# A change to a kernel

A Trainium2 kernel in raw Bass. Each change is traced through the code before it is run; then its result is given, and at the end why.

## The kernel

This version passes the check below. Lines that stand in the diff are not repeated here, as marked.

~~~python
from contextlib import ExitStack
import concourse.bass as bass
from concourse import mybir
F32 = mybir.dt.float32
F32R = mybir.dt.float32r
I32 = mybir.dt.int32
ALU = mybir.AluOpType
ACT = mybir.ActivationFunctionType
B, F, D = 512, 27, 128
DENSE, H1, H2 = 16, 512, 256
P = 128
STRIP = 32
# ... lines 13 to 38 stand in the diff
SLOTS = max(N_GATHERED)
AT_ID = [sum(N_GATHERED[:i]) for i in range(len(TILES))]
PER_BANK = BANK // P
GROUPS = [[range(g, min(g + PER_BANK, ng)) for g in range(0, ng, PER_BANK)] for ng in N_GATHERED]
TURN_BANKS = 2
K_STEPS = (F - 1) // 2
PAIRS = F * K_STEPS
BLOCKS = -(-(PAIRS + DENSE) // P)
PAIRS_IN = [min(P, PAIRS - c * P) for c in range(BLOCKS)]
K_IN = [min(P, PAIRS + DENSE - c * P) for c in range(BLOCKS)]
# ... lines 49 to 90 stand in the diff
        n = min(len(UNITS), used + MARK_BUFS)
# ... lines 92 to 98 stand in the diff
    with ctx:
        def sb(name, shape, dt=F32):
            return ctx.enter_context(nc.sbuf_tensor(name, shape, dt))
        def pb(name, shape):
            return ctx.enter_context(nc.psum_tensor(name, shape, F32))
        def sem(name):
            return ctx.enter_context(nc.semaphore(name))
        ids_sb = sb("ids_sb", [P, sum(N_GATHERED)], I32)
# ... lines 107 to 120 stand in the diff
        pairs = sb("pairs", [P, F, K_STEPS])
        pairs_flat = pairs[:, :, :].rearrange("p a k -> p (a k)")
        zT = sb("zT", [P, BLOCKS, B])
        w1_sb = sb("w1_sb", [P, BLOCKS, H1])
        w2_sb = sb("w2_sb", [P, M1, H2])
        small_sb = sb("small_sb", [P, M1 + M2 + M2])
        b1_sb, b2_sb, w3_sb = small_sb[:, 0:M1], small_sb[:, M1:M1 + M2], small_sb[:, M1 + M2:]
        h1T = sb("h1T", [P, M1, P])
        h2T = sb("h2T", [P, M2, P])
        y_sb = sb("y_sb", [1, B])
        ident = sb("ident", [P, P])
        turn_ps = pb("turn_ps", [P, TURN_BANKS, BANK])
        ids_ps = pb("ids_ps", [P, 2, BANK])
        gram_ps = pb("gram_ps", [P, STRIP, STRIP])
# ... lines 135 to 140 stand in the diff
        small_in = sem("small_in")
        dense_in = sem("dense_in")
        ident_zero = sem("ident_zero")
        ident_ready = sem("ident_ready")
        row_no_made = sem("row_no_made")
# ... lines 146 to 151 stand in the diff
        low_ready = sem("low_ready")
        spread = sem("spread")
        marked = sem("marked")
        marked_too = sem("marked_too")
        away_ready = sem("away_ready")
        marks_used = sem("marks_used")
        turned = sem("turned")
        taken = sem("taken")
        products = sem("products")
        regrouped = sem("regrouped")
        repeated = sem("repeated")
        early_ready = sem("early_ready")
        late_ready = sem("late_ready")
        paired = sem("paired")
        z_ready = sem("z_ready")
        l1_done = sem("l1_done")
        h1_ready = sem("h1_ready")
        l2_done = sem("l2_done")
        h2_ready = sem("h2_ready")
# ... lines 171 to 178 stand in the diff
            return turn_ps[:, e % (TURN_BANKS + 2 if e < FIRST_RING else TURN_BANKS), :]
        def mark_of(unit, c):
            n = JOBS[unit[0]][1]
            return marks[:, UNITS.index(unit) % MARK_BUFS, (c - unit[1]) * n:(c - unit[1] + 1) * n]
        def marks_of(unit):
            j, c0, c1 = unit
            return marks[:, UNITS.index(unit) % MARK_BUFS, 0:(c1 - c0) * JOBS[j][1]].rearrange(
                "p (c b) -> p c b", c=c1 - c0)
        def window(n, a0, a1):
            flat = gram[0:n, :, :].rearrange("p j i -> p (j i)")
            start = flat[:, (a0 + 1) * STRIP + a0:]
            return bass.AP(start.tensor, start.offset,
                           [list(start.ap[0]), [STRIP + 1, a1 - a0], [STRIP, K_STEPS]])
        block = ctx.enter_context(nc.Block())
        @block.sync
# ... lines 194 to 211 stand in the diff
        @block.gpsimd
        def _(pool):
            nc.gpsimd.memset(ident[:, :], 0.0).then_inc(ident_zero, 1)
# ... lines 215 to 222 stand in the diff
                for s in range(N_GATHERED[i]):
                    if i >= ROW_BUFS and s % PER_BANK == 0:
                        pool.wait_ge(turned, TURNS.index(("turn", i - ROW_BUFS, s // PER_BANK)) + 1)
                    nc.gpsimd.indirect_dma_start(
                        out=rows[0:n, i % ROW_BUFS, s, :], out_offset=None, in_=tables[PLACES[s]],
                        in_offset=bass.IndirectOffsetOnAxis(ap=ids_sb[0:n, AT_ID[i] + s:AT_ID[i] + s + 1], axis=0),
                    ).then_inc(row_in[i % ROW_BUFS][s], 16)
# ... lines 230 to 240 stand in the diff
                    if j >= 2:
                        pe.wait_ge(away_ready, j - 1)
                    nc.tensor.matmul(chain[:, j % 2, 0:n], pick[:, j, :], fids_r[:, b0:b0 + n],
                                     start=True, stop=True)
                if j >= 2:
                    pe.wait_ge(marked, through(BY_DVE, j - 2))
                nc.tensor.matmul(ids_ps[:, j % 2, 0:n], pick[:, j, :], fids_r[:, b0:b0 + n],
                                 start=True, stop=True).then_inc(spread, 1)
            def warm(times, bank):
                for _ in range(times):
                    nc.tensor.matmul(bank[:, 0:P], ident[:, :], ident[:, :], start=True, stop=True)
            pe.wait_ge(ident_ready, 1)
            warm(WARM_FIRST, turn_ps[:, 0, :])
            pe.wait_ge(fids_ready, 1)
            pe.wait_ge(pick_ready, 1)
            spread_ids(0)
            spread_ids(1)
            warm(WARM_SECOND, turn_ps[:, 0, :])
            pe.wait_ge(gram_cleared, 1)
# ... lines 260 to 273 stand in the diff
                        else:
                            pe.wait_ge(marked, BY_DVE.index(unit) + 1)
                        for c in range(c0, c1):
# ... lines 277 to 289 stand in the diff
                                                   rows[0:n, i % ROW_BUFS, s, :], ident[0:n, 0:n])
# ... lines 291 to 315 stand in the diff
                        last = nc.tensor.transpose(chain[0:PAIRS_IN[c], step[2], c * P:c * P + n],
                                                   pairs_flat[0:n, c * P:c * P + PAIRS_IN[c]],
                                                   ident[0:n, 0:n])
# ... lines 319 to 355 stand in the diff
                                                start=c == 0, stop=c == M2 - 1)
                    last.then_inc(l3_done, 1)
# ... lines 358 to 371 stand in the diff
                u = UNITS.index(unit)
                if c0 == 0:
# ... lines 374 to 393 stand in the diff
                        dve.wait_ge(late_ready, i)
                    nc.vector.transpose(gram[0:n, 0:F, :], gram_ps[0:n, :, 0:F].rearrange("p s j -> p j s"),
                                        ).then_inc(regrouped, 1)
                    dve.wait_ge(regrouped, i + 1)
                    if i >= 1:
                        dve.wait_ge(paired, 2 * i)
                    nc.vector.tensor_copy(pairs[0:n, 0:EARLY, :], window(n, 0, EARLY)).then_inc(early_ready, 1)
                elif kind == "pairs":
                    b0, n = TILES[i]
                    dve.wait_ge(paired, 2 * i + more[0] + 1)
                    for c in PART_BLOCKS[more[0]]:
                        last = nc.vector.tensor_copy(zT[0:PAIRS_IN[c], c, b0:b0 + n],
                                                     chain[0:PAIRS_IN[c], more[0], c * P:c * P + n])
# ... lines 407 to 436 stand in the diff
                for unit in units:
                    if unit[1] == 0 and unit[0] + 1 < len(JOBS):
# ... lines 439 to 445 stand in the diff
                                   ring_bank(step)[:, 0:n]).then_inc(taken, 1)
                elif kind == "turn":
                    b0, n = TILES[i]
                    group = GROUPS[i][step[2]]
                    turns += 1
                    act.wait_ge(turned, turns)
# ... lines 452 to 458 stand in the diff
                                   gram[0:n, 0:K_STEPS, K_STEPS:F]).then_inc(repeated, 1)
                    act.wait_ge(repeated, i + 1)
# ... lines 461 to 478 stand in the diff
                    nc.scalar.copy(y_sb[0:1, b0:b0 + n], chain[0:1, 0, 0:n]).then_inc(y_ready, 1)
def kernel(**inputs):
    import concourse.bacc as bacc
    import numpy as np
    from concourse.bass_utils import run_bass_kernel_spmd
    order = []
    for a in range(F):
        for k in range(1, K_STEPS + 1):
            low, high = sorted((PLACES[a], PLACES[(a + k) % F]))
            order.append(high * (high - 1) // 2 + low)
    order += range(PAIRS, PAIRS + DENSE)
    ids = np.asarray(inputs["ids"])
    w1 = np.asarray(inputs["W_top1"])
# ... lines 492 to 498 stand in the diff
        "small": np.concatenate([x.reshape(-1, P).T for x in (b1, b2, w3)], axis=1),
        "denseT": np.ascontiguousarray(np.asarray(inputs["dense_ctx"]).T),
    }
    nc = bacc.Bacc("TRN2", target_bir_lowering=False, num_devices=1)
    at = {n: nc.dram_tensor(n, a.shape, mybir.dt.from_np(a.dtype), kind="ExternalInput").ap()
          for n, a in arrays.items()}
    out = nc.dram_tensor("y", (1, B), F32, kind="ExternalOutput").ap()
    build(nc, at["ids"], at["found_ids"], [at[f"tbl_{f}"] for f in range(F)],
          at["w1"], at["w2"], at["small"], at["denseT"], out)
    result = run_bass_kernel_spmd(nc, [arrays], core_ids=[0])
    return result.results[0]["y"].reshape(B, 1)
~~~

## The check

Each version is built for the chip and then run in the instruction-level simulator with its race detector on. The run must end, and the outputs must be finite and agree with the reference within bounds. A version can fail by a data race, a semaphore race, a deadlock, NaN or inf, wrong values, a read of memory that it has not written, or a refusal by the build. The simulator fills memory that was never written with NaN and refuses most reads of bytes that still belong to an earlier tile.

## Change 1, to the kernel above

~~~diff
--- before.py
+++ after.py
@@ -13,26 +13,35 @@
 BANK = 512
 M1, M2 = H1 // P, H2 // P
 TILES = [(b, P) for b in range(0, B, P)]
-ROWS, ROWS_EACH = 1000, 8
-TP = ROWS // ROWS_EACH
+TP = 125
 TP_EVEN = TP // 16 * 16
-FOUND = [(1, 0), (2, 0), (8, 0), (12, 0), (15, 0), (17, 128), (18, 128), (22, 128), (23, 128), (25, 256)]
-JOBS = [(s0, B - s0) for _, s0 in FOUND]
+FOUND = [(1, 0, 8), (2, 0, 8), (8, 0, 8), (12, 0, 8), (15, 0, 8), (17, 0, 8),
+         (18, 128, 8), (22, 128, 8), (23, 128, 8), (25, 128, 8), (0, 128, 10), (3, 128, 10)]
+JOBS = [(s0, B - s0) for _, s0, _ in FOUND]
+CHUNKS = [c for _, _, c in FOUND]
+MOST = max(CHUNKS)
 NEEDED = [len([1 for s0, _ in JOBS if s0 <= b0]) for b0, _ in TILES]
 MARK_SIZE = 1024
 def chunks(n):
     return 1 << (MARK_SIZE // n).bit_length() - 1
-UNITS = [(j, c, c + chunks(n)) for j, (_, n) in enumerate(JOBS) for c in range(0, ROWS_EACH, chunks(n))]
+UNITS = [(j, c, c + chunks(n)) for j, (_, n) in enumerate(JOBS) for c in range(0, CHUNKS[j], chunks(n))]
+def units_of(j):
+    return [u for u in UNITS if u[0] == j]
+HALF = [units_of(j)[(len(units_of(j)) + 1) // 2][1] for j in range(len(JOBS))]
+def chunks_in(j, h):
+    return (0, HALF[j]) if h == 0 else (HALF[j], CHUNKS[j])
+def units_in(j, h):
+    return [u for u in units_of(j) if (u[1] >= HALF[j]) == bool(h)]
 HELPED = 4
-BY_ACT = [u for u in UNITS if u[0] < HELPED and u[2] == ROWS_EACH]
+BY_ACT = [u for u in UNITS if u[0] < HELPED and u[2] == CHUNKS[u[0]]]
 BY_DVE = [u for u in UNITS if u not in BY_ACT]
 MB = 8
 MARK_BUFS, RAW_BUFS, SPLIT_BUFS, ROW_BUFS = MB, 3, 3, 2
-def units_of(j):
-    return [u for u in UNITS if u[0] == j]
 def through(units, j):
     return len([u for u in units if u[0] <= j])
-PLACES = [f for f in range(F) if f not in [x for x, _ in FOUND]] + [f for f, _ in FOUND[::-1]]
+def highs(j, h):
+    return h + 1 if j == 0 else j + 2
+PLACES = [f for f in range(F) if f not in [x for x, _, _ in FOUND]] + [f for f, _, _ in FOUND[::-1]]
 def place_of(j):
     return F - 1 - j
 N_GATHERED = [F - n for n in NEEDED]
@@ -49,42 +58,43 @@
 DENSE_AT = PAIRS_IN[-1]
 PART_BLOCKS = [[0], list(range(1, BLOCKS))]
 EARLY = P // K_STEPS + 1
-WARM_ROWS = 6
-WARM = 5
-WARM_FIRST = 4
-WARM_SECOND = 5
+WARM_FIRST = 8
+WARM_SECOND = 6
+GRAM_PARTS = 4
 def steps():
     turns = [[("turn", i, g) for g in range(len(GROUPS[i]))] for i in range(len(TILES))]
+    halves = [("find", j, h) for j in range(NEEDED[0], len(JOBS)) for h in range(2)]
+    def gram(i, between):
+        out = []
+        for q in range(GRAM_PARTS):
+            out += [("gram", i, q)] + between[q]
+        return out
+    def l1(i):
+        return [("l1", i, m) for m in range(M1)]
+    def l2(i):
+        return [("l2", i, m) for m in range(M2)]
     order = []
-    first = NEEDED[0]
-    for j in range(first):
-        order += [("find", j), turns[0].pop(0)]
-    order += turns[0][:-1] + turns[0][-1:]
-    for i in range(len(TILES)):
-        t = turns[i + 1] if i + 1 < len(TILES) else []
-        lo, hi = NEEDED[i], NEEDED[min(i + 1, len(TILES) - 1)]
-        cut = [lo + (hi - lo) * x // 3 for x in range(4)]
-        f = [[("find", j) for j in range(cut[x], cut[x + 1])] for x in range(3)]
-        l2 = [("l2", i - 1)] if 0 < i < len(TILES) - 1 else []
-        l3 = [("l3", i - 1)] if i else []
-        if i + 1 < len(TILES):
-            order += [("gram", i, 0)] + t[:1] + [("gram", i, 1)] + l2 + f[0] + t[1:2] + l3
-        else:
-            order += [("gram", i, 0)] + l3 + [("gram", i, 1)]
-        if i + 1 == len(TILES):
-            order += [("warm", WARM)]
-        order += [("pairs", i, 0)] + t[2:3] + [("pairs", i, 1)] + f[1]
-        if i + 2 < len(TILES):
-            order += t[3:4] + f[2] + t[4:] + [("l1", i)]
-        else:
-            order += [("l1", i)] + t[3:4] + [("l2", i)] + t[4:]
-    order += [("l3", i)]
+    for j in range(NEEDED[0]):
+        order += [("find", j, 0), ("find", j, 1)] + turns[0][j:j + 1]
+    order += turns[0][NEEDED[0]:]
+    h, t = halves, turns[1]
+    order += gram(0, [h[0:1], h[1:2], h[2:3], h[3:4]])
+    order += t[0:1] + [("pairs", 0, 0), ("pairs", 0, 1)] + h[4:5] + l1(0) + h[5:6] + t[1:2] + h[6:9] + t[2:3] + h[9:]
+    order += t[3:]
+    t = turns[2]
+    order += gram(1, [[("l2", 0, 0)], [("l2", 0, 1)], t[0:1], t[1:2]])
+    order += [("l3", 0)] + t[2:3] + [("pairs", 1, 0), ("pairs", 1, 1)] + t[3:]
+    t = turns[3]
+    order += gram(2, [[x] for x in l1(1)])
+    order += t[0:1] + l2(1) + [("pairs", 2, 0), ("pairs", 2, 1)] + t[1:2] + [("l3", 1)] + t[2:3] + l1(2) + t[3:]
+    order += gram(3, [[("l2", 2, 0)], [("l2", 2, 1)], [("l3", 2)], []])
+    order += [("pairs", 3, 0), ("pairs", 3, 1)] + l1(3) + l2(3) + [("l3", 3)]
     return order
 STEPS = steps()
-RING = [s for s in STEPS if s[0] in ("find", "turn")]
+RING = [s for s in STEPS if s[0] == "turn" or s[0] == "find" and s[2] == 1]
 FIRST_RING = len([s for s in STEPS[:STEPS.index(("gram", 0, 0))] if s in RING])
-LAST_FIRST_TURN = ("turn", 0, len(GROUPS[0]) - 1)
 TURNS = [s for s in STEPS if s[0] == "turn"]
+CHAIN = [(s, 0 if s[0] == "l3" else s[2] % 2) for s in STEPS if s[0] in ("pairs", "l1", "l2", "l3")]
 def marks_order():
     made, used, before = 0, 0, []
     for s in STEPS:
@@ -92,7 +102,7 @@
         before.append(UNITS[made:n])
         made = max(made, n)
         if s[0] == "find":
-            used += len(units_of(s[1]))
+            used += len(units_in(s[1], s[2]))
     return before
 def build(nc, ids, found_ids, tables, w1, w2, small, denseT, out):
     ctx = ExitStack()
@@ -107,14 +117,14 @@
         rows = sb("rows", [P, ROW_BUFS, SLOTS, D])
         rowsT = sb("rowsT", [P, B * F])
         rowsT_f = rowsT[:, :].rearrange("p (b f) -> p f b", f=F)
-        raw = sb("raw", [TP, RAW_BUFS, ROWS_EACH * D])
-        high = sb("high", [TP, SPLIT_BUFS, ROWS_EACH * D], F32R)
-        low = sb("low", [TP, SPLIT_BUFS, ROWS_EACH * D], F32R)
+        raw = sb("raw", [TP, RAW_BUFS, MOST * D])
+        high = sb("high", [TP, SPLIT_BUFS, MOST * D], F32R)
+        low = sb("low", [TP, SPLIT_BUFS, MOST * D], F32R)
         fids = sb("fids", [len(FOUND), B], I32)
-        fids_r = sb("fids_r", [len(FOUND), B], F32R)
-        pick = sb("pick", [len(FOUND), len(FOUND), P], F32R)
-        row_no_i = sb("row_no_i", [P, ROWS_EACH], I32)
-        row_no = sb("row_no", [P, ROWS_EACH])
+        fids_r = sb("fids_r", [P, B], F32R)
+        pick = sb("pick", [P, len(FOUND), P], F32R)
+        row_no_i = {c: sb(f"row_no_i{c}", [P, c], I32) for c in sorted(set(CHUNKS))}
+        row_no = {c: sb(f"row_no{c}", [P, c]) for c in sorted(set(CHUNKS))}
         away = sb("away", [TP, MARK_SIZE])
         marks = sb("marks", [TP, MARK_BUFS, MARK_SIZE], F32R)
         gram = sb("gram", [P, F + K_STEPS, STRIP])
@@ -135,6 +145,7 @@
         chain = pb("chain", [P, 2, BANK])
         ids_in = sem("ids_in")
         fids_in = sem("fids_in")
+        first_half_in = [sem(f"first_half_in{h}") for h in range(2)]
         raw_in = [sem(f"raw_in{r}") for r in range(RAW_BUFS)]
         w1_in = sem("w1_in")
         w2_in = sem("w2_in")
@@ -146,6 +157,7 @@
         row_no_ready = sem("row_no_ready")
         gram_cleared = sem("gram_cleared")
         pick_ready = sem("pick_ready")
+        fids_cleared = sem("fids_cleared")
         fids_ready = sem("fids_ready")
         row_in = [[sem(f"row_in{r}_{s}") for s in range(SLOTS)] for r in range(ROW_BUFS)]
         high_ready = sem("high_ready")
@@ -171,8 +183,10 @@
         l3_done = sem("l3_done")
         y_ready = sem("y_ready")
         out_done = sem("out_done")
+        def ring_at(step):
+            return RING.index(step[:2] + (1,) if step[0] == "find" else step)
         def ring_bank(step):
-            e = RING.index(step)
+            e = ring_at(step)
             if e < FIRST_RING and e % (TURN_BANKS + 2) >= TURN_BANKS:
                 at = (e % (TURN_BANKS + 2) - TURN_BANKS) * STRIP // 2
                 return gram_ps[:, at:at + STRIP // 2, :].rearrange("p g j -> p (g j)")
@@ -194,18 +208,30 @@
         def _(sp):
             sp.dma_start(ids_sb[:, :], ids).then_inc(ids_in, 16)
             sp.dma_start(fids[:, :], found_ids).then_inc(fids_in, 16)
-            for k, (f, _) in enumerate(FOUND):
+            for k, (f, _, c) in enumerate(FOUND):
                 if k >= RAW_BUFS:
-                    sp.wait_ge(low_ready, k - RAW_BUFS + 1)
-                whole = tables[f].rearrange("(p r) d -> p (r d)", r=ROWS_EACH)
-                for p0, p1 in ((0, TP_EVEN), (TP_EVEN, TP)):
-                    sp.dma_start(raw[p0:p1, k % RAW_BUFS, :], whole[p0:p1, :]).then_inc(raw_in[k % RAW_BUFS], 16)
+                    sp.wait_ge(low_ready, 2 * (k - RAW_BUFS + 1))
+                whole = tables[f].rearrange("(p r) d -> p (r d)", r=c)
+                if k == 0:
+                    for h in range(2):
+                        d0, d1 = (x * D for x in chunks_in(k, h))
+                        sp.dma_start(raw[TP_EVEN:TP, k, d0:d1], whole[TP_EVEN:TP, d0:d1]).then_inc(first_half_in[h], 16)
+                else:
+                    for p0, p1 in ((0, TP_EVEN), (TP_EVEN, TP)):
+                        sp.dma_start(raw[p0:p1, k % RAW_BUFS, 0:c * D],
+                                     whole[p0:p1, :]).then_inc(raw_in[k % RAW_BUFS], 16)
                 if k == 1:
                     sp.dma_start(small_sb[:, :], small).then_inc(small_in, 16)
-            sp.dma_start(zT[DENSE_AT:DENSE_AT + DENSE, BLOCKS - 1, :], denseT).then_inc(dense_in, 16)
-            for c in range(BLOCKS):
-                sp.dma_start(w1_sb[0:K_IN[c], c, :], w1[c * P:c * P + K_IN[c], :]).then_inc(w1_in, 16)
-            sp.dma_start(w2_sb[:, :, :], w2.rearrange("(m p) n -> p m n", p=P)).then_inc(w2_in, 16)
+                if k == 4:
+                    sp.dma_start(zT[DENSE_AT:DENSE_AT + DENSE, BLOCKS - 1, :], denseT).then_inc(dense_in, 16)
+                if 4 <= k < 4 + BLOCKS:
+                    c = k - 4
+                    whole_16 = K_IN[c] // 16 * 16
+                    for p0, p1 in ((0, whole_16), (whole_16, K_IN[c])):
+                        if p1 > p0:
+                            sp.dma_start(w1_sb[p0:p1, c, :], w1[c * P + p0:c * P + p1, :]).then_inc(w1_in, 16)
+                if k == 4 + BLOCKS:
+                    sp.dma_start(w2_sb[:, :, :], w2.rearrange("(m p) n -> p m n", p=P)).then_inc(w2_in, 16)
             sp.wait_ge(y_ready, len(TILES))
             sp.dma_start(out, y_sb[:, :]).then_inc(out_done, 16)
             sp.wait_ge(out_done, 16)
@@ -215,8 +241,9 @@
             pool.wait_ge(ident_zero, 1)
             nc.gpsimd.affine_select(out=ident[:, :], in_=ident[:, :], compare_op=ALU.not_equal, fill=1.0,
                                     base=0, pattern=[[-1, P]], channel_multiplier=1).then_inc(ident_ready, 1)
-            nc.gpsimd.iota(row_no_i[:, :], pattern=[[1, ROWS_EACH]], base=0,
-                           channel_multiplier=ROWS_EACH).then_inc(row_no_made, 1)
+            for c in row_no_i:
+                nc.gpsimd.iota(row_no_i[c][:, :], pattern=[[1, c]], base=0,
+                               channel_multiplier=c).then_inc(row_no_made, 1)
             for i, (_, n) in enumerate(TILES):
                 if i == 0:
                     pool.wait_ge(ids_in, 16)
@@ -230,11 +257,25 @@
         @block.tensor
         def _(pe):
             def use_ring(step):
-                e = RING.index(step)
+                e = ring_at(step)
                 banks = TURN_BANKS + 2 if e < FIRST_RING else TURN_BANKS
                 if e >= banks:
                     pe.wait_ge(taken, e - banks + 1)
                 return ring_bank(step)
+            def chain_free(step):
+                at = [s for s, _ in CHAIN].index(step)
+                before = [s for s, bank in CHAIN[:at] if bank == CHAIN[at][1]]
+                if not before:
+                    return
+                kind, i, *part = before[-1]
+                if kind == "pairs":
+                    pe.wait_ge(z_ready, 2 * i + part[0] + 1)
+                elif kind == "l1":
+                    pe.wait_ge(h1_ready, M1 * i + part[0] + 1)
+                elif kind == "l2":
+                    pe.wait_ge(h2_ready, M2 * i + part[0] + 1)
+                else:
+                    pe.wait_ge(y_ready, i + 1)
             def spread_ids(j):
                 b0, n = JOBS[j]
                 if j < HELPED:
@@ -260,14 +301,15 @@
             in_ring = 0
             for step in STEPS:
                 kind, i = step[:2]
-                in_ring += kind in ("find", "turn")
+                in_ring += step in RING
                 if kind == "find":
                     _, n = JOBS[i]
-                    bank = use_ring(step)
-                    pe.wait_ge(low_ready, i + 1)
-                    for unit in units_of(i):
+                    half = step[2]
+                    bank = use_ring(step) if half == 0 else ring_bank(step)
+                    pe.wait_ge(low_ready, 2 * i + half + 1)
+                    for unit in units_in(i, half):
                         _, c0, c1 = unit
-                        if c1 == ROWS_EACH and i + 2 < len(JOBS):
+                        if c1 == CHUNKS[i] and i + 2 < len(JOBS):
                             spread_ids(i + 2)
                         if unit in BY_ACT:
                             pe.wait_ge(marked_too, BY_ACT.index(unit) + 1)
@@ -277,13 +319,11 @@
                             for part in (high, low):
                                 last = nc.tensor.matmul(
                                     bank[:, 0:n], part[:, i % SPLIT_BUFS, c * D:(c + 1) * D], mark_of(unit, c),
-                                    start=c == 0 and part is high, stop=c == ROWS_EACH - 1 and part is low)
+                                    start=c == 0 and part is high, stop=c == CHUNKS[i] - 1 and part is low)
                         last.then_inc(marks_used, 1)
                 elif kind == "turn":
                     n = TILES[i][1]
                     bank = use_ring(step)
-                    if step == LAST_FIRST_TURN:
-                        warm(WARM_ROWS, bank)
                     for m, s in enumerate(GROUPS[i][step[2]]):
                         pe.wait_ge(row_in[i % ROW_BUFS][s], 16 * (i // ROW_BUFS + 1))
                         last = nc.tensor.transpose(bank[:, m * n:(m + 1) * n],
@@ -291,25 +331,24 @@
                     last.then_inc(turned, 1)
                 elif kind == "gram":
                     b0, n = TILES[i]
-                    half = step[2]
-                    if half == 0:
+                    part = step[2]
+                    if part == 0:
                         pe.wait_ge(taken, in_ring)
                         if i >= 1:
                             pe.wait_ge(regrouped, i)
-                    for g in range(half * STRIP // 2, (half + 1) * STRIP // 2):
+                    for g in range(part * STRIP // GRAM_PARTS, (part + 1) * STRIP // GRAM_PARTS):
                         for s in range(n // STRIP):
                             at = (b0 + s * STRIP + g) * F
                             places = rowsT[:, at:at + F]
                             last = nc.tensor.matmul(gram_ps[s * STRIP:s * STRIP + F, g, 0:F], places, places,
                                                     start=True, stop=True)
-                    if half == 1:
+                    if part == GRAM_PARTS - 1:
                         last.then_inc(products, 1)
                 elif kind == "pairs":
                     n = TILES[i][1]
+                    chain_free(step)
                     if step[2] == 0:
                         pe.wait_ge(early_ready, i + 1)
-                        if i >= 1:
-                            pe.wait_ge(y_ready, i)
                     else:
                         pe.wait_ge(late_ready, i + 1)
                     for c in PART_BLOCKS[step[2]]:
@@ -319,37 +358,35 @@
                     last.then_inc(paired, 1)
                 elif kind == "l1":
                     b0, n = TILES[i]
-                    if i == 0:
-                        pe.wait_ge(w1_in, 16 * BLOCKS)
+                    m = step[2]
+                    if i == 0 and m == 0:
+                        pe.wait_ge(w1_in, 16 * (BLOCKS + 1))
                         pe.wait_ge(dense_in, 16)
-                    for m in range(M1):
-                        if m >= 2:
-                            pe.wait_ge(h1_ready, M1 * i + m - 1)
-                        for c in range(BLOCKS):
-                            if m == 0 and c < 2:
-                                pe.wait_ge(z_ready, 2 * i + c + 1)
-                            last = nc.tensor.matmul(chain[:, m % 2, m * P:m * P + n],
-                                                    w1_sb[0:K_IN[c], c, m * P:(m + 1) * P],
-                                                    zT[0:K_IN[c], c, b0:b0 + n],
-                                                    start=c == 0, stop=c == BLOCKS - 1)
-                        last.then_inc(l1_done, 1)
+                    chain_free(step)
+                    for c in range(BLOCKS):
+                        if m == 0 and c < 2:
+                            pe.wait_ge(z_ready, 2 * i + c + 1)
+                        last = nc.tensor.matmul(chain[:, m % 2, m * P:m * P + n],
+                                                w1_sb[0:K_IN[c], c, m * P:(m + 1) * P],
+                                                zT[0:K_IN[c], c, b0:b0 + n],
+                                                start=c == 0, stop=c == BLOCKS - 1)
+                    last.then_inc(l1_done, 1)
                 elif kind == "l2":
                     n = TILES[i][1]
-                    if i == 0:
+                    m = step[2]
+                    if i == 0 and m == 0:
                         pe.wait_ge(w2_in, 16)
-                    pe.wait_ge(h1_ready, M1 * i + M1 - 1)
-                    for m in range(M2):
-                        for c in range(M1):
-                            if m == 0 and c == M1 - 1:
-                                pe.wait_ge(h1_ready, M1 * i + M1)
-                            last = nc.tensor.matmul(chain[:, m % 2, m * P:m * P + n],
-                                                    w2_sb[:, c, m * P:(m + 1) * P], h1T[:, c, 0:n],
-                                                    start=c == 0, stop=c == M1 - 1)
-                        last.then_inc(l2_done, 1)
-                elif kind == "warm":
-                    warm(i, turn_ps[:, 0, :])
+                    chain_free(step)
+                    for c in range(M1):
+                        if m == 0:
+                            pe.wait_ge(h1_ready, M1 * i + c + 1)
+                        last = nc.tensor.matmul(chain[:, m % 2, m * P:m * P + n],
+                                                w2_sb[:, c, m * P:(m + 1) * P], h1T[:, c, 0:n],
+                                                start=c == 0, stop=c == M1 - 1)
+                    last.then_inc(l2_done, 1)
                 elif kind == "l3":
                     n = TILES[i][1]
+                    chain_free(step)
                     for c in range(M2):
                         pe.wait_ge(h2_ready, M2 * i + c + 1)
                         last = nc.tensor.matmul(chain[0:1, 0, 0:n], w3_sb[:, c:c + 1], h2T[:, c, 0:n],
@@ -358,14 +395,23 @@
         @block.vector
         def _(dve):
             nc.vector.memset(gram_ps[:, :, :], 0.0).then_inc(gram_cleared, 1)
+            nc.vector.memset(fids_r[:, :].bitcast(F32), 0.0).then_inc(fids_cleared, 1)
             dve.wait_ge(ident_ready, 1)
-            nc.vector.tensor_copy(pick[:, :, :], ident[0:len(FOUND), 0:len(FOUND)].rearrange("p (k o) -> p k o", o=1)
-                                  .to_broadcast([len(FOUND), len(FOUND), P])).then_inc(pick_ready, 1)
-            dve.wait_ge(row_no_made, 1)
-            nc.vector.tensor_copy(row_no[:, :], row_no_i[:, :]).then_inc(row_no_ready, 1)
+            nc.vector.tensor_copy(pick[:, :, :], ident[:, 0:len(FOUND)].rearrange("p (k o) -> p k o", o=1)
+                                  .to_broadcast([P, len(FOUND), P])).then_inc(pick_ready, 1)
+            dve.wait_ge(row_no_made, len(row_no))
+            for c in row_no:
+                nc.vector.tensor_copy(row_no[c][:, :], row_no_i[c][:, :]).then_inc(row_no_ready, 1)
+            dve.wait_ge(fids_cleared, 1)
             dve.wait_ge(fids_in, 16)
-            nc.vector.tensor_copy(fids_r[:, :], fids[:, :]).then_inc(fids_ready, 1)
-            dve.wait_ge(row_no_ready, 1)
+            nc.vector.tensor_copy(fids_r[0:len(FOUND), :], fids[:, :]).then_inc(fids_ready, 1)
+            dve.wait_ge(row_no_ready, len(row_no))
+            def subtract(j, h):
+                dve.wait_ge(high_ready, highs(j, h))
+                d0, d1 = (x * D for x in chunks_in(j, h))
+                nc.vector.tensor_tensor(low[:, j % SPLIT_BUFS, d0:d1], raw[:, j % RAW_BUFS, d0:d1],
+                                        high[:, j % SPLIT_BUFS, d0:d1].bitcast(F32),
+                                        ALU.subtract).then_inc(low_ready, 1)
             def mark(unit):
                 j, c0, c1 = unit
                 n = JOBS[j][1]
@@ -374,20 +420,17 @@
                     dve.wait_ge(spread, j + 1)
                 if u >= MARK_BUFS:
                     dve.wait_ge(marks_used, u - MARK_BUFS + 1)
-                which = row_no[0:TP, c0:c1].rearrange("p (c o) -> p c o", o=1)
+                which = row_no[CHUNKS[j]][0:TP, c0:c1].rearrange("p (c o) -> p c o", o=1)
                 index = ids_ps[0:TP, j % 2, 0:n].rearrange("p (o b) -> p o b", o=1)
                 nc.vector.tensor_tensor(marks_of(unit), index.to_broadcast([TP, c1 - c0, n]),
                                         which.to_broadcast([TP, c1 - c0, n]), ALU.is_equal).then_inc(marked, 1)
-                if c0 == 0:
-                    dve.wait_ge(high_ready, j + 1)
-                    nc.vector.tensor_tensor(low[:, j % SPLIT_BUFS, :], raw[:, j % RAW_BUFS, :],
-                                            high[:, j % SPLIT_BUFS, :].bitcast(F32),
-                                            ALU.subtract).then_inc(low_ready, 1)
+                if c0 in (0, HALF[j]):
+                    subtract(j, int(c0 != 0))
             for (kind, i, *more), units in zip(STEPS, marks_order()):
                 for unit in units:
                     if unit in BY_DVE:
                         mark(unit)
-                if kind == "gram" and more[0] == 1:
+                if kind == "gram" and more[0] == GRAM_PARTS - 1:
                     n = TILES[i][1]
                     dve.wait_ge(products, i + 1)
                     if i >= 1:
@@ -407,30 +450,41 @@
                     last.then_inc(z_ready, 1)
         @block.scalar
         def _(act):
+            first = tables[FOUND[0][0]].rearrange("(p r) d -> p (r d)", r=CHUNKS[0])
+            for h in range(2):
+                d0, d1 = (x * D for x in chunks_in(0, h))
+                act.dma_start(raw[0:TP_EVEN, 0, d0:d1], first[0:TP_EVEN, d0:d1]).then_inc(first_half_in[h], 16)
             def split(k):
-                act.wait_ge(raw_in[k % RAW_BUFS], 32 * (k // RAW_BUFS + 1))
+                if k >= RAW_BUFS:
+                    act.wait_ge(raw_in[k % RAW_BUFS], 32 * (k // RAW_BUFS + (k % RAW_BUFS > 0)))
+                else:
+                    act.wait_ge(raw_in[k], 32)
                 if k >= SPLIT_BUFS:
                     act.wait_ge(marks_used, through(UNITS, k - SPLIT_BUFS))
-                nc.scalar.copy(high[:, k % SPLIT_BUFS, :], raw[:, k % RAW_BUFS, :]).then_inc(high_ready, 1)
+                nc.scalar.copy(high[:, k % SPLIT_BUFS, 0:CHUNKS[k] * D],
+                               raw[:, k % RAW_BUFS, 0:CHUNKS[k] * D]).then_inc(high_ready, 1)
             def mark(unit):
                 j, c0, c1 = unit
                 n = JOBS[j][1]
                 u = UNITS.index(unit)
                 if j == 0:
-                    act.wait_ge(row_no_ready, 1)
+                    act.wait_ge(row_no_ready, len(row_no))
                 act.wait_ge(spread, j + 1)
                 if j >= 1:
                     act.wait_ge(marked_too, j)
                 for c in range(c0, c1):
                     last = nc.scalar.activation(away[:, (c - c0) * n:(c - c0 + 1) * n], chain[0:TP, j % 2, 0:n],
-                                                ACT.Abs, bias=row_no[0:TP, c:c + 1], scale=-1.0)
+                                                ACT.Abs, bias=row_no[CHUNKS[j]][0:TP, c:c + 1], scale=-1.0)
                 last.then_inc(away_ready, 1)
                 act.wait_ge(away_ready, j + 1)
                 if u >= MARK_BUFS:
                     act.wait_ge(marks_used, u - MARK_BUFS + 1)
                 nc.scalar.activation(marks[:, u % MARK_BUFS, 0:(c1 - c0) * n], away[:, 0:(c1 - c0) * n], ACT.Relu,
                                      bias=1.0, scale=-1.0).then_inc(marked_too, 1)
-            split(0)
+            for h in range(2):
+                act.wait_ge(first_half_in[h], 32)
+                d0, d1 = (x * D for x in chunks_in(0, h))
+                nc.scalar.copy(high[:, 0, d0:d1], raw[:, 0, d0:d1]).then_inc(high_ready, 1)
             turns = 0
             for step, units in zip(STEPS, marks_order()):
                 kind, i = step[:2]
@@ -439,7 +493,7 @@
                         split(unit[0] + 1)
                     if unit in BY_ACT:
                         mark(unit)
-                if kind == "find":
+                if kind == "find" and step[2] == 1:
                     b0, n = JOBS[i]
                     act.wait_ge(marks_used, through(UNITS, i))
                     nc.scalar.copy(rowsT_f[:, place_of(i), b0:b0 + n],
@@ -452,7 +506,7 @@
                     src = ring_bank(step)[:, 0:len(group) * n]
                     nc.scalar.copy(rowsT_f[:, group[0]:group[-1] + 1, b0:b0 + n],
                                    src.rearrange("p (f b) -> p f b", b=n)).then_inc(taken, 1)
-                elif kind == "gram" and step[2] == 1:
+                elif kind == "gram" and step[2] == GRAM_PARTS - 1:
                     n = TILES[i][1]
                     act.wait_ge(regrouped, i + 1)
                     nc.scalar.copy(gram[0:n, F:F + K_STEPS, K_STEPS:F],
@@ -461,18 +515,18 @@
                     nc.scalar.copy(pairs[0:n, EARLY:F, :], window(n, EARLY, F)).then_inc(late_ready, 1)
                 elif kind == "l1":
                     n = TILES[i][1]
-                    if i == 0:
+                    m = step[2]
+                    if i == 0 and m == 0:
                         act.wait_ge(small_in, 16)
-                    for m in range(M1):
-                        act.wait_ge(l1_done, M1 * i + m + 1)
-                        nc.scalar.activation(h1T[:, m, 0:n], chain[:, m % 2, m * P:m * P + n], ACT.Relu,
-                                             bias=b1_sb[:, m:m + 1]).then_inc(h1_ready, 1)
+                    act.wait_ge(l1_done, M1 * i + m + 1)
+                    nc.scalar.activation(h1T[:, m, 0:n], chain[:, m % 2, m * P:m * P + n], ACT.Relu,
+                                         bias=b1_sb[:, m:m + 1]).then_inc(h1_ready, 1)
                 elif kind == "l2":
                     n = TILES[i][1]
-                    for m in range(M2):
-                        act.wait_ge(l2_done, M2 * i + m + 1)
-                        nc.scalar.activation(h2T[:, m, 0:n], chain[:, m % 2, m * P:m * P + n], ACT.Relu,
-                                             bias=b2_sb[:, m:m + 1]).then_inc(h2_ready, 1)
+                    m = step[2]
+                    act.wait_ge(l2_done, M2 * i + m + 1)
+                    nc.scalar.activation(h2T[:, m, 0:n], chain[:, m % 2, m * P:m * P + n], ACT.Relu,
+                                         bias=b2_sb[:, m:m + 1]).then_inc(h2_ready, 1)
                 elif kind == "l3":
                     b0, n = TILES[i]
                     act.wait_ge(l3_done, i + 1)
@@ -492,7 +546,7 @@
     b1, b2, w3 = (np.asarray(inputs[n]) for n in ("b_top1", "b_top2", "W_top3"))
     arrays = {
         "ids": np.concatenate([ids[b0:b0 + n, PLACES[:ng]] for (b0, n), ng in zip(TILES, N_GATHERED)], axis=1),
-        "found_ids": np.ascontiguousarray(ids[:, [f for f, _ in FOUND]].T),
+        "found_ids": np.ascontiguousarray(ids[:, [f for f, _, _ in FOUND]].T),
         **{f"tbl_{f}": np.asarray(inputs[f"tbl_{f}"]) for f in range(F)},
         "w1": np.ascontiguousarray(w1[order]),
         "w2": np.asarray(inputs["W_top2"]),
~~~

### Trace

1. Hunks in order.
 - Constants: FOUND gains a chunk count, JOBS grows to 12, CHUNKS holds ten 8s and two 10s, UNITS is per job, and HALF and units_in are new.
 - STEPS: find is split into halves, gram into 4 parts, l1 and l2 per m. RING keeps only turns and second halves. CHAIN is new.
 - Buffers: raw, high and low widen to 10*128; fids_r and pick grow to 128 partitions; row_no becomes two tiles.
 - Semaphores: first_half_in[2] and fids_cleared are new; low_ready and high_ready counts change.
 - Sync, Pool, PE, DVE and ACT bodies follow those changes.

2. Tables. Is every FOUND table divisible? TP=125 needs 1000 rows for c=8 and 1250 for c=10. The sizes of tables 0 and 3 are not printed, so no verdict can rest on them; explicit counts of 10 for tables 0 and 3 look like 1250-row tables.

3. JOBS: j0..5 have n=512, j6..11 have s0=128, n=384. chunks(512): 1024//512=2, bit_length 2, 1<<1=2. chunks(384): 1024//384=2, also 2. CHUNKS 8 gives 4 units, 10 gives 5. UNITS total 40+10=50. HALF: 4 units give index 2, chunk 4; 5 units give index 3, chunk 6. NEEDED=[6,12,12,12]. N_GATHERED=[21,15,15,15]. GROUPS: 6 groups for tile 0 (five of 4, one of 1), then 4 groups (4,4,4,3).

4. STEPS. Six finds in tile 0 each take turns[0][j:j+1], and turns[0][6:] is empty. halves has 12 entries, for j=6..11. gram(0) takes h0..h3, then h4, h5, h6..8, h9.. cover all 12. t[0:1], t[1:2], t[2:3], t[3:] cover four turns in each later tile: gram(1) uses turns[2] groups 0 and 1, then 2 and 3; gram(2) is followed by turns[3] 0, 1, 2, 3. Every list is complete.

5. rowsT. gram(0) interleaves finds of j6 and j7, which write tiles 1..3 columns only (b0=128 on). Gram 0 needs taken >= in_ring. In_ring counts RING members before it, 6 finds+6 turns=12; FIRST_RING=12. Gram 1 requires all turns of tile 1 and jobs 6..11, all earlier in STEPS. This closes the operand order, since ACT handles ring steps in STEPS order and increments taken.

6. Ring banks. The first 12 entries use 4 banks, including gram_ps halves at e%4 of 2 and 3. Later entries use e%2 of turn_ps. At e=12, wait taken>=11, so entry 10 (bank 2) is done; bank 0 was last used by entry 8. e=13 waits taken>=12, entry 11 included; bank 1 was used by 9. Half 0 waits through use_ring and half 1 reuses the same ring_at. Between two halves in gram(0): half 0 of j6 (bank 0), gram part 1, half 1 of j6. No other bank 0 writer falls between. After h4 (j8 half 0) come l1(0), then h5; chain is separate. Accumulation with start on c==0 and stop on the last c remains open across matmuls in other banks, which the Trainium skill permits, since first_mm clears only its own bank. Warm writes turn_ps bank 0 only before the first find.

7. Chain versus spread. spread_ids(0..3) write chain[:, j%2, 0:n] for HELPED jobs, read by ACT's Abs. spread_ids(2) and (3) are issued in find(0), find(1). First chain use afterward is pairs(0,0), where chain_free returns at once with no before. Have Abs reads of j=2 and 3 ended? Find 3's last unit is BY_ACT, PE waits marked_too>=4, which follows away_ready. That closes it.

8. ids_ps: spread_ids(j) waits marked through BY_DVE j-2. For HELPED jobs the last unit is read from chain, so ids_ps is read only by DVE. spread_ids(i+2) occurs inside unit c1==CHUNKS[i] before its mark wait; DVE has marked earlier units of i but for i>=4 the last unit is DVE's. PE waits marked>=through(BY_DVE,i), satisfied when DVE makes unit i's last mark. Does marks room permit? u-8 used, and units through i are within 8 of used. Fine.

9. marks_order: the before list uses min(len, used+8) and used grows by units_in. DVE at step s makes units up to used+8, each waiting marks_used>=u-7, which is at most used at that step. PE at a find step waits marks from u<used+8: units in the find are at most 3. No cycle seen from this. DVE mark also runs subtract(j,h) at c0==0 and c0==HALF[j]. Is a HALF unit ever BY_ACT? BY_ACT is chunk 6..8, HALF is 4; no. For j10, units 0,2,4,6,8 and HALF 6, DVE. low_ready total 2 per job, in order; PE waits 2*i+half+1. Correct.

10. high_ready: job 0 gives 2, then one per job: job j at j+2. highs(0,0)=1, (0,1)=2, (j)=j+2. Correct. split(j+1) happens on ACT when unit (j,0) comes up. split(k) for k>=3 waits marks_used>=through(UNITS,k-3): k=3 at unit (2,0), u=8. That unit comes up when used+8>8, so after find(0,0); used=2 there, giving units 8,9 at the step find(0,1). The wait is marks_used>=4, i.e. PE finishing find(0,1) itself. PE find(0,1) needs marks of units 2,3: unit 3 is BY_ACT, made in ACT's first batch. low_ready 2 needs high job 0. No cycle. DVE in that batch marks unit 8 and subtracts job 2, high_ready>=4 from split(2), issued at unit (1,0) in the first batch. Good.

11. Does a later split deadlock? split(11) at unit (10,0), u=40, waits through(8)=36. ACT reaches it at the step with used>=33, i.e. used=34 at find(8,1), whose PE work needs units 34,35 by DVE. Those were made earlier. ACT's own waits precede its taken for that step, and PE finishing find(8,1) needs no further ACT work: its ring wait was on half 0. But spread_ids(10) there needs marked through 8, made by DVE. Is find(8,1)'s predecessor gated on ACT? pairs(0) and l1(0) precede it, ACT did those earlier in order. Closes. split(10) at (9,0), u=36: reached with used=30 (covers to 37) at the step after find(7,0); that is find(7,1), wait through(7)=32, the step itself. gram(0) parts between need nothing more. Fine.

12. Gram final: DVE and ACT act at part 3. Before the gram(0) part 3 step, PE has find(7,1) after part 3 or before? between[2]=h2, between[3]=h3; find(7,1) follows part 3. ACT at part 3 waits regrouped; DVE at that step first makes units for used=30, up to 38: its units 36,37 wait marks_used>=29 and 30. 30 is used after find(7,0), before part 3 on PE. But unit 36 starts job 9: subtract(9,0) needs high_ready>=11 from split(9), at ACT unit (8,0), u=32, which needs through(6)=28. Those lie at the step with used=26 (part 1 after find(6,0)), covering 32,33; ACT waits marks_used>=28, PE's find(6,1), after part 1, needing units 26,27 marked. Fine. But which index holds which? Steps find(7,1) is where used=30 or the intervening part 3: before.append runs at part 3, the step following find(7,0), so units 36,37 and split(10) fall at gram part 3. ACT split(10) then waits marks_used>=32, PE find(7,1), which PE runs after part 3.

13. This corrects step 11: does find(7,1) depend on ACT or DVE work at part 3? PE issues part 3 without waits, then find(7,1): half 1 uses ring_bank, no taken wait; low_ready>=16 is from unit (7,4), u=30, earlier; marks 30,31 earlier; spread_ids(9) waits marked through 7 (units through 31). All earlier, so it completes and split(10) proceeds.

14. raw reuse: sync waits low_ready>=2*(k-2), job k-3's two subtractions; high's copy precedes them. raw_in: slot 0's first fill is k=3, expected 32*(1+0)=32; slot 1 k=4: 32*2=64. Right. For job 0, sync loads partitions 112..125 and ACT 0..112, each half 32. At slot r, two increments in flight belong to one total.

15. Stale-byte and SBUF checks: high and low are read only to CHUNKS[i]*D; fids_r's zero fill is awaited before rows 0..12 are written, and PE's fids_ready follows it. pick: ident[:,0:12] broadcast puts 1 at partition k; rows 12..127 are 0. Contraction over 128 is right. Per-partition growth: raw, high, low 9 bufs*256*4=9,216; pick 12*128*4-10*128*4=1,024. Total: rows 2*21*512=21,504 (SLOTS was 22 if five were needed), rowsT 55,296, raw/high/low 46,080, marks 32,768, away 4,096, pick 6,144, fids 4,096, gram 40*128=5,120, pairs 1,404, zT 3*2048, w1 6,144, w2 4,096, h1T/h2T 3,072, y 2,048, ident 512: about 198,500, under about 208 KiB by more than 5 KiB.

16. w1: PAIRS=351, K_IN=[128,128,111]; splits 128,128,96+15, so 4 increments, 16*(BLOCKS+1)=64. w2 at k=7. l1(0) needs w1 before all finds finish: k=4..6 need low_ready up to 2*4=8, early. zT dense rows 95..111 in block 2, pairs rows 0..95: disjoint.

17. CHAIN banks: 512-wide columns. pairs(i,0) bank 0, pairs(i,1) bank 1 with z_ready 2i+1, 2i+2. l1 m uses m%2, l2 m%2, l3 0. l1(0,0) waits z_ready 1; l1(0,1) after pairs 1; m=2 waits h1_ready 1. Between chained entries the last user of the bank is awaited, so PE never meets a reader in that bank. l2(0,0) waits h1_ready 3, then c up to 4. pairs(1,0) waits y_ready 1; pairs(1,1) waits l2(0,1), h2_ready 2.

18. h1T and h2T reuse: ACT writes h1T for l1(1) after l1_done, issued on PE after l2(0). l1(1) lies in gram(2), l2(1) after; l1(2) after l2(1); l2(2) in gram(3); l1(3) after. l1_done in PE program order implies earlier matmuls finished. l3(1) precedes l2(2); l3(2) in gram(3) precedes l2(3); h2T is safe. zT is column-disjoint by tile.

19. ACT/DVE order against PE: gram(2) holds l1(1) parts, and l1 m=2 waits h1_ready 5, ACT in step order; ACT's part 3 follows all but l1(1,3). ACT at part 3 waits regrouped 3 from DVE, which needs products from PE part 3; PE reaches it. gram(3) part 3 follows l3(2), or before its chain needs: l3(2) precedes it, fine. DVE's pairs(2) waits paired, PE l2(1) earlier. PE gram(2) part 0 waits taken for tile 2 turns and regrouped 2, both already in step order.

20. Gram clear of F..STRIP rows: gram_ps ring use in the first ring overwrites zeros there, with finite values, before transpose reads. The window excludes padding. Rotation: table PLACES at a changed order is matched by order in the host code.

21. Forecast: no fault survives. The riskiest access is split(10) at gram part 3, closed by find(7,1) needing only earlier marks and low_ready; unprinted table heights remain the doubt.

Verdict before the run: it passes the check (chance of passing: 80 in 100).

### Result

The version deadlocked.

~~~text
DeadlockException: Deadlock detected!
simulate(): machine quiescent with 30 timeline(s) still parked — deadlock:
  Core 0: PE waits for ACT, ACT waits for PE.
  Core 0: PE is stuck at I-753 (Matmult, kernel.py:369): h1_ready (Sem178) is 0 and must be >= 1. ACT I-1791 (Activation, kernel.py:522) would add 1, but comes 2 instructions after I-1788, where ACT is stuck; 15 more instructions would add to it.
  Core 0: ACT is stuck at I-1788 (TensorCopy, kernel.py:464): marks_used (Sem167) is 34 and must be >= 36. PE I-765 (Matmult, kernel.py:320) would add 1, but comes 10 instructions after I-753, where PE is stuck; 15 more instructions would add to it.
  Core 0: PL is stuck at I-279 (RegisterMove, just before kernel.py:253): turned (Sem168) is 7 and
~~~

## Trying a fix

PE waits in `l1` for `h1_ready` 1; ACT waits in `split` for `marks_used` 36, with 34 counted. The message is cut in Pool's line. 36 is `through(UNITS, 8)`, so this is `split(11)`, called at unit 40, job 10's first. After `find(8,0)`, `used` is 34, so `marks_order` admits units 40 and 41 at the next step. The new order makes that `l1(0,0)`, not `find(8,1)` as trace step 11 held. ACT therefore waits for `find(8,1)` before its first Relu, while PE at `("l1", 0, 2)` needs that Relu before reaching `find(8,1)`. A repair must keep ACT-dependent PE work out from between the two halves. Joining them in `steps()` keeps the mark schedule and buffer waits. The other late splits, 9 and 10, have only a gram part between their halves, which waits for nothing there.

~~~diff
--- before.py
+++ after.py
@@ -80,5 +80,5 @@
     h, t = halves, turns[1]
     order += gram(0, [h[0:1], h[1:2], h[2:3], h[3:4]])
-    order += t[0:1] + [("pairs", 0, 0), ("pairs", 0, 1)] + h[4:5] + l1(0) + h[5:6] + t[1:2] + h[6:9] + t[2:3] + h[9:]
+    order += t[0:1] + [("pairs", 0, 0), ("pairs", 0, 1)] + h[4:6] + l1(0) + t[1:2] + h[6:9] + t[2:3] + h[9:]
     order += t[3:]
     t = turns[2]
~~~

`find(8,1)` needs only marks 34 and 35 and `low_ready` 18, all made earlier, so `marks_used` reaches 36 and `split(11)` runs before ACT's `l1(0,0)`. Its `spread_ids(10)` also frees DVE's unit 40. The order of `RING` and `CHAIN` is unchanged, and no buffer grows. Units 42 and 43 now come at `l1(0,0)`, with their counts already met. A fault in the later tiles, which the deadlock kept from running, remains the main risk. Chance of passing: 85 in 100.

The patched version passed the check.

The run confirms that joining the halves of job 8 removes the deadlock and that the check finds no further fault in the later tiles; the patched version was not run on a chip. It cures the cycle and gives up `l1(0)` between those halves. "A repair must keep" is too strong: `split(11)` could follow ACT's wait in `find(8,1)`. "Keeps the mark schedule" is false: units 42 and 43 move to `l1(0,0)`. ACT's "first Relu" is only its first in `l1`; `mark` used Relu before. "Their halves", said of splits 9 and 10, must be read as the halves of jobs 6 and 7, whose finds those splits wait for.

## Why change 1 failed

The rule is that an action fetched ahead may wait only for work that PE reaches without help from anything behind that action on the same engine. It follows from the code's waits, with ACT strict FIFO and matmuls in program order by the Trainium skill. Before the change a find step added a whole job to `used`, so the finds that a split waited for preceded the step that called it. A chip should hang too (not run).

The trace in hindsight. Step 11 failed at "used=34 at find(8,1)": it took find(8,1) for the step after find(8,0), though the printed `h[4:5] + l1(0) + h[5:6]` puts four l1 steps between. Its "PE finishing find(8,1) needs no further ACT work" is false as well, and so is "ACT did those earlier in order" for l1(0).

Step 12 found the very same misplacement for split(10) at gram part 3, and step 13 closed only that one. It was harmless there because gram part 3 and find(7,1) after it wait for nothing that ACT does behind split(10). Neither step returned to split(11).

Step 17 even recorded "m=2 waits h1_ready 1", the other half of the cycle, without asking what ACT does before that activation. Step 21's "no fault survives" therefore did not hold for the failing version. Step 9's "No cycle seen from this" spoke only of the DVE marks and stands.

To carry over. When a step is split into halves with other work interleaved, recompute at which step each prefetched action now lands, and check that the work which meets its wait needs nothing that stands behind that action on the action's own engine. A misplacement found for one item is to be rechecked for every other item of that loop.
